# Multi-layer graph network over a 0/1 adjacency of 2708 nodes

A Trainium2 kernel in Tile, and a series of changes to it. Each change is traced through the code, then its result is given.

`binary` works on N = 2708 rows as T = 22 row tiles and six column blocks `E0`, the last of them 148 columns wide. Adjacency tiles are kept as fp8, rounded by the scalar or vector engine into a three-slot ring `m`, and multiplied on the tensor engine with high and low halves of the features into PSUM accumulators. A density loop of 22 steps gathers rows from DRAM and accumulates `ys_acc`, and a last block scales these sums, multiplies them by the adjacency and adds the result to `xs` for `out`. Checks on the vector engine write one column of `odd` per adjacency tile, and `flag` records whether any entry is neither 0 nor 1. Data and slot waits are generated from the recorded accesses, and inside `in_order` each engine also keeps the order in which its instructions are traced.

## The inputs

The reference program's inputs, by name, type and shape:

~~~text
x: float32 [2708, 128]
adj: float32 [2708, 2708]
L0_gnn_weight: float32 [128, 128]
L0_gnn_att_src: float32 [1, 128]
L0_gnn_att_dst: float32 [1, 128]
L1_gnn_weight: float32 [128, 128]
L2_gnn_W_n: float32 [128, 128]
L2_gnn_b_n: float32 [128]
L2_gnn_W_c: float32 [128, 128]
L2_gnn_b_c: float32 [128]
L2_gnn_gamma: float32 [128]
L2_gnn_beta: float32 [128]
L3_gnn_W: float32 [128, 128]
L3_gnn_a: float32 [1, 256]
~~~

## The kernel

This version passes the check below. Parts that the changes do not touch are left out, as marked.

~~~python
from contextlib import ExitStack, contextmanager
import concourse.bass as bass
import concourse.tile as tile
from concourse import mybir
from concourse.masks import make_identity
from concourse._compat import with_exitstack
F32 = mybir.dt.float32
BF16 = mybir.dt.bfloat16
I32 = mybir.dt.int32
U8 = mybir.dt.uint8
F8 = mybir.dt.float8e4
F32R = mybir.dt.float32r
AF = mybir.ActivationFunctionType
ALU = mybir.AluOpType
AX = mybir.AxisListType
@with_exitstack
def binary(
    ctx: ExitStack,
    tc: tile.TileContext,
    flag: bass.AP,
    x: bass.AP,
    adj: bass.AP,
# ... lines 23 to 36 left out
):
    nc = tc.nc
    P = 128
    N, D = x.shape
    assert D == P
    T = -(-N // P)
    TF = N // P
    NPAD = T * P
    TAIL = N - TF * P
    HALF = N // 2
    BW = 452
    CUTS = [0, BW, 2 * BW, HALF, HALF + BW, HALF + 2 * BW, N]
    BLK = list(zip(CUTS[:-1], CUTS[1:]))
    E0 = [(c, min(c + 512, N)) for c in range(0, N, 512)]
    TILES = [range(c // P, min(c // P + 4, T)) for c, _ in E0]
    NB = len(E0)
    CUT = 3 * 512
    NLAST = 4
    def rows(t):
        return min(P, N - t * P)
    def cols(t):
        return slice(t * P, (t + 1) * P)
    def vcols(t):
        return slice(t * P, t * P + rows(t))
    def tiles_of(b):
        return slice(TILES[b][0], TILES[b][-1] + 1)
    def spans(b):
        lo = E0[b][0]
        return slice(lo, lo + len(TILES[b]) * P)
    nc.scalar.preload_act_table_set("natural_log_exp_and_others")
    dram = ctx.enter_context(tc.tile_pool(name="dram", bufs=1, space=bass.MemoryType.DRAM))
    const = ctx.enter_context(tc.tile_pool(name="const", bufs=1))
    big = ctx.enter_context(tc.tile_pool(name="big", bufs=1))
    small = ctx.enter_context(tc.tile_pool(name="small", bufs=2))
    ps_acc = ctx.enter_context(tc.tile_pool(name="ps_acc", bufs=1, space=bass.MemoryType.PSUM))
    ps = ctx.enter_context(tc.tile_pool(name="ps", bufs=2, space=bass.MemoryType.PSUM))
    def bank():
        return ps.tile([P, 512], F32, tag="bank", name="bank")
    def acc_bank(b):
        return ps_acc.tile([P, 512], F32, tag=f"acc{b}", name=f"acc{b}")
    adj8_d = dram.tile([NPAD, N], F8, name="adj8_d")
    adjt8_d = dram.tile([N, N], U8, name="adjt8_d")
    xs = big.tile([P, T, D], F32, name="xs")
# ... lines 80 to 86 left out
    ident = const.tile([P, P], F32, name="ident")
    make_identity(nc, ident)
    ones = const.tile([P, P], F32, name="ones")
    nc.gpsimd.memset(ones, 1.0)
    neg_half = const.tile([P, T], F32, name="neg_half")
    nc.gpsimd.memset(neg_half, -0.5)
    def load(name, shape, src, queue):
        t = const.tile(shape, F32, name=name)
        queue.dma_start(t, src)
        return t
    def vectors(name, vs, queue):
        row = const.tile([len(vs), P], F32, name=name + "_r")
# ... lines 99 to 102 left out
        t = const.tile([P, len(vs)], F32, name=name)
# ... lines 104 to 107 left out
    def transposed(name, w):
        p = bank()
        nc.tensor.transpose(p[:, :P], w, ident)
        t = const.tile([P, P], F32, name=name)
        nc.vector.tensor_copy(t, p[:, :P])
        return t
    def with_scores(name, w_rhs, w_lhs, pair):
        e = const.tile([P, P + 2], F32, name=name)
# ... lines 116 to 121 left out
    d_spread = const.tile([P, P], F32, name="d_spread")
    nc.vector.tensor_copy(d_spread, w0_ext[:, P + 1 : P + 2].to_broadcast([P, P]))
    row_b = big.tile([P, NPAD], F32, name="row_b")
    def inv_sqrt(dst, src, add):
        n = src.shape[-1]
        s = small.tile([P, T], F32, tag="isq", name="isq")
        nc.vector.tensor_scalar_add(s[:, :n], src, add)
        nc.gpsimd.tensor_tensor(dst, s[:, :n], neg_half[:, :n], ALU.pow)
    st = big.tile([P, T, 6], F32, name="st")
    mv = big.tile([P, T, 2], F32, name="mv")
    rstd = big.tile([P, T], F32, name="rstd")
    shift = big.tile([P, T], F32, name="shift")
# ... lines 134 to 146 left out
    def turned(p, src, b):
        for q in range(len(TILES[b])):
            nc.tensor.transpose(p[:, cols(q)], src[:, q, :], ident)
    def turned_flat(p, src, b):
        for q in range(len(TILES[b])):
            nc.tensor.transpose(p[:, cols(q)], src[:, cols(q)], ident)
# ... lines 153 to 160 left out
    deg = const.tile([P, T], F32, name="deg")
    nc.gpsimd.memset(deg, 0.0)
    odd = const.tile([P, T], F32, name="odd")
    nc.gpsimd.memset(odd, 0.0)
    dis = const.tile([P, T], F32, name="dis")
    gstack = ctx.enter_context(ExitStack())
    mid = ctx.enter_context(ExitStack())
    graph = gstack.enter_context(tc.tile_pool(name="graph", bufs=1))
    adjt8 = graph.tile([P, T, N], F8, name="adjt8")
    nc.gpsimd.memset(adjt8[:, TF, :].bitcast(I32), 0)
    streaming = ExitStack()
    stream = streaming.enter_context(tc.tile_pool(name="stream", bufs=4))
    def fill(src, t):
        a = stream.tile([P, N], F32, tag="a", name="a")
# ... lines 175 to 178 left out
    def convert(t, a):
        return nc.scalar.activation(adjt8[: rows(t), t, :], a[: rows(t), :], AF.Sign, saturate=False)
    FIRST_T = [0, 1, 2, 3]
    EARLY = [4, 5, 6, 7, 8, 9, TF]
    LATE = [t for t in range(T) if t not in FIRST_T + EARLY]
    AFTER = {4 + 2 * i: t for i, t in enumerate(EARLY)}
    SUMMED = [t for t in range(T - 2) if t % 2 == 0]
    @contextmanager
    def in_order():
        traced = nc.cur_bb.bb.instructions
        latest = traced[-1]
        yield
        start = next(k for k in reversed(range(len(traced))) if traced[k] is latest) + 1
        before_it = {}
        for k, ins in enumerate(traced):
            if k >= start and ins.engine in before_it:
                tc.add_manual_dep(
                    ins,
                    before_it[ins.engine].name,
                    mybir.DependencyInfo(mybir.DependencyClass.NoSync, mybir.DependencyReason.DATA),
                    reason="in_order",
                )
            before_it[ins.engine] = ins
    edge_pool = tc.tile_pool(name="edge", bufs=2, side="right")
    edge = edge_pool.__enter__()
    hw_last = edge.tile([P, 2, P], F32, tag="hw_last", name="hw_last", bufs=1)
    with ExitStack() as s0:
        l0 = s0.enter_context(tc.tile_pool(name="l0", bufs=1))
        hw = l0.tile([P, T, P], F32, name="hw")
        acc_d = l0.tile([P, N], F32, name="acc_d")
        esw = l0.tile([P, T, 2, 2], F32, name="esw")
        nc.vector.memset(esw, 0.0)
        es = l0.tile([P, T], F32, name="es")
        sg = l0.tile([P, T], F32, name="sg")
        one_hot = l0.tile([P, 2, 2], F32, name="one_hot")
# ... lines 214 to 218 left out
        for b in range(NB):
            w = len(TILES[b]) * P
            h = l0.tile([P, 4, P], F32, tag="hn", name="hn", bufs=2)
# ... lines 222 to 224 left out
            hT = l0.tile([P, 512], F32, tag="hT", name="hT", bufs=2)
# ... lines 226 to 269 left out
        for t in range(T):
            a = fill(adj, t)
            taus[t] = []
            for h, (h0, h1) in enumerate(((0, CUT), (CUT, N))):
                tau = edge.tile([P, h1 - h0], F32, tag=f"tau{h}", name=f"tau{h}")
# ... lines 275 to 291 left out
            a8 = l0.tile([P, N], F8, tag="a8", name="a8", bufs=2)
# ... lines 293 to 312 left out
    stream = mid.enter_context(tc.tile_pool(name="stream2", bufs=3, reuse_waits="tile"))
    late = {t: None for t in LATE}
    ys = mid.enter_context(tc.tile_pool(name="ys", bufs=1, reuse_waits="tile"))
    y_hi = ys.tile([P, T, P], F32R, tag="y_hi", name="y_hi")
    y_lo = ys.tile([P, T, P], F32R, tag="y_lo", name="y_lo")
    cast = mid.enter_context(tc.tile_pool(name="cast", bufs=3, reuse_waits="tile"))
    def normed():
        return cast.tile([P, 4, P], F32, tag="y", name="y", bufs=2)
    def halves(hi, lo, src, b):
        ts = tiles_of(b)
        n = len(TILES[b])
        nc.vector.tensor_copy(hi[:, ts, :], src[:, :n, :])
        nc.vector.tensor_sub(lo[:, ts, :], src[:, :n, :], hi[:, ts, :].bitcast(F32))
    def ln_stats(b):
        ts = tiles_of(b)
        for t in TILES[b]:
            nc.vector.bn_stats(st[:, t, :], xs[:, t, :])
        for t in TILES[b]:
            nc.vector.bn_aggr(mv[:, t, :], st[:, t, :])
        inv_sqrt(rstd[:, ts], mv[:, ts, 1], 1e-5)
    def ln_scale(b, factor=None):
        ts = tiles_of(b)
        if factor is not None:
            nc.vector.tensor_mul(rstd[:, ts], rstd[:, ts], factor[:, ts])
        nc.vector.scalar_tensor_tensor(shift[:, ts], mv[:, ts, 0], -1.0, rstd[:, ts], ALU.mult, ALU.mult)
    def ln_apply(b, dst):
        for q, t in enumerate(TILES[b]):
            nc.scalar.activation(
                dst[:, q, :], xs[:, t, :], AF.Relu, bias=shift[:, t : t + 1], scale=rstd[:, t : t + 1]
            )
    def rounded(src, lo, hi, eng):
        m = cast.tile([P, 2048], F32R, tag="m", name="m")
        if eng is nc.scalar:
            nc.scalar.copy(m[:, : hi - lo], src[:, lo:hi])
        else:
            nc.vector.tensor_copy(m[:, : hi - lo], src[:, lo:hi])
        return m
    def to_row(b, acc, eng):
        lo, hi = E0[b]
        (nc.scalar.copy if eng is nc.scalar else nc.vector.tensor_copy)(row_b[:, lo:hi], acc[:, : hi - lo])
    PASSES = ([0, 1, 2, 3], [4, 5])
    first_p, second_p = PASSES
    PHASES = [first_p, second_p, first_p, second_p]
    SLOTS = 4 * T
    width = [sum(E0[b][1] - E0[b][0] for b in p) / 512 for p in PHASES]
    TICK = [sum(width[: k // T]) * T + width[k // T] * (k % T) for k in range(SLOTS)]
    due = [[] for _ in range(SLOTS)]
    def put(tick, f, *args):
        k = max(k for k in range(SLOTS) if TICK[k] <= tick or k == 0)
        due[k].append((tick, len(due[k]), f, args))
    h2 = {}
    deg1 = const.tile([P, T], F32, name="deg1")
    rdeg = const.tile([P, T], F32, name="rdeg")
    rdeg_t = const.tile([T, P], F32, name="rdeg_t")
    rdeg_d = dram.tile([NPAD], F32, name="rdeg_d")
    bias = const.tile([P, 1], F32, name="bias")
    den_sb = edge.tile([66, 512], F32, tag="den_sb", name="den_sb", bufs=1)
    rden = small.tile([P, 4, 2, 3], F32, tag="rden", name="rden", bufs=1)
    st2 = small.tile([P, NB, 6], F32, tag="st2", name="st2", bufs=1)
    tot = small.tile([P, 8], F32, tag="tot", name="tot", bufs=1)
    zs, y0 = {}, {}
    def turn0(b):
        zs[b] = p = bank()
        turned_flat(p, row_b[:, spans(b)], b)
# ... lines 377 to 383 left out
    def norm0(b):
        ln_scale(b, dis)
        y0[b] = normed()
        ln_apply(b, y0[b])
    def halves0(b):
        halves(y_hi, y_lo, y0.pop(b), b)
    def ahead(t):
        late[t] = fill(adj_t, t)
# ... lines 392 to 401 left out
    WIDE = 16
    def load_group(base, g):
        a = stream.tile([P, N], F32, tag="a", name="a")
        k = WIDE if base else 4
        end = N if base else E0[first_p[-1]][1]
        w = end - base if base else N
        v = a.bitcast(F8)[:, : k * w].rearrange("p (q i) -> p q i", q=k)
        n = min(k, T - k * g)
        o = 0 if base else base
        nc.sync.dma_start(
            v[:, :n, o : o + end - base],
# ... lines 413 to 416 left out
    def cast_engine(k):
        phase, t = divmod(k, T)
        if phase == 0:
            by_act = k < 2 or k in (8, 12) or (k > 15 and k % 2 == 0)
        elif phase == 3:
            by_act = t % 3 != 2
        elif phase == 1:
            by_act = t % 3 == 2
        else:
            by_act = t % 3 == 0
        return nc.scalar if by_act else nc.vector
    def prepare(k):
        if k >= SLOTS:
            return
        phase, t = divmod(k, T)
        base, end = E0[PHASES[phase][0]][0], E0[PHASES[phase][-1]][1]
        if phase < 2:
            tiles_m[k] = rounded(adjt8[:, t, :], base, end, cast_engine(k))
        else:
            tiles_m[k] = rounded(groups[base, t], 0, end - base, cast_engine(k))
    def add_own(k):
        phase, t = divmod(k, T)
        if phase > 1:
            return
        base, end = E0[PHASES[phase][0]][0], E0[PHASES[phase][-1]][1]
        own = vcols(t)
        if base <= own.start < end:
            r = rows(t)
            o = slice(own.start - base, own.stop - base)
            m = tiles_m[k]
            nc.vector.tensor_add(m[:r, o], m[:r, o].bitcast(F32), ident[:r, :r])
    sums_of = {}
    def add_products(k, blocks, pop=True):
        phase, t = divmod(k, T)
        parts = (y_hi, y_lo) if phase < 2 else (h2_hi, h2_lo)
        base = E0[PHASES[phase][0]][0]
        if (phase, blocks[0]) not in sums_of:
            for b in blocks:
                sums_of[phase, b] = acc_bank(b)
        for b in blocks:
            lo, hi = E0[b]
            for i, part in enumerate(parts):
                nc.tensor.matmul(
                    sums_of[phase, b][:, : hi - lo],
                    part[:, t, :],
                    tiles_m[k][:, lo - base : hi - base],
                    start=t == 0 and i == 0,
                    stop=t == T - 1 and i == 1,
                )
# ... lines 466 to 471 left out
    def relu1(b):
        p = zs.pop(b)
        y0[b] = o = lay.tile([P, 4, P], F32, tag="o", name="o", bufs=1)
# ... lines 475 to 485 left out
    def norm1(b):
        ln_scale(b)
        h2[b] = normed()
        ln_apply(b, h2[b])
    def halves1(b):
        halves(h2_hi, h2_lo, h2[b], b)
    def turn1(b):
        zs[b] = p = bank()
        turned(p, h2.pop(b), b)
    def copy1(b):
        p = zs.pop(b)
        w = len(TILES[b]) * P
        y0[b] = hT = lay.tile([P, 512], F32, tag="hT", name="hT2")
        nc.scalar.copy(hT[:, :w], p[:, :w])
    def centre1(b):
        lo, hi = E0[b]
        zs[b] = p = bank()
        nc.tensor.matmul(p[:, : hi - lo], wc_t, y0.pop(b)[:, : hi - lo], start=True, stop=True)
    def bias1(b):
        lo, hi = E0[b]
        nc.scalar.activation(row_b[:, lo:hi], zs.pop(b)[:, : hi - lo], AF.Identity, bias=bias)
    def mean2(b):
        lo, hi = E0[b]
        w = hi - lo
        agg = lay.tile([P, 512], F32, tag="hT", name="agg")
        phase = 2 if b in first_p else 3
        nc.vector.tensor_mul(agg[:, :w], sums_of[phase, b][:, :w], rdeg_row[0][:, lo:hi])
        zs[b] = p = bank()
        nc.tensor.matmul(p[:, :w], wn_t, agg[:, :w], start=True, stop=True)
    def add2(b):
        lo, hi = E0[b]
        w = hi - lo
        nc.vector.tensor_add(row_b[:, lo:hi], row_b[:, lo:hi], zs.pop(b)[:, :w])
        nc.vector.bn_stats(st2[:, b, :], row_b[:, lo:hi])
    unchecked = list(range(T))
    proofs = []
    def fetch_check(pool, tag, queue):
        t = unchecked.pop(0)
        a = pool.tile([P, N], F32, tag=tag, name="chk")
        r = rows(t)
        proofs.append(
            lambda: nc.vector.scalar_tensor_tensor(
                a[:r], a[:r], 1.0, a[:r], ALU.is_equal, ALU.not_equal, accum_out=odd[:r, t : t + 1]
            )
        )
        return queue.dma_start(a[:r, :], adj_t[t * P : t * P + r, :])
    def check():
        return proofs.pop(0)()
    rdeg_row = []
    def load_rdeg():
        rdeg_row.append(stream.tile([P, N], F32, tag="a", name="rdeg_row"))
        nc.sync.dma_start(rdeg_row[0], rdeg_d[:N].partition_broadcast(P))
    def store_t(g):
        n = min(4, TF - 4 * g)
        nc.sync.dma_start(
            adjt8_d[4 * g * P : (4 * g + n) * P, :].rearrange("(q p) i -> p q i", p=P),
            adjt8[:, 4 * g : 4 * g + n, :].bitcast(U8),
        )
        if 4 * g + n == TF:
            nc.sync.dma_start(adjt8_d[TF * P :, :], adjt8[:TAIL, TF, :].bitcast(U8))
    with in_order():
        nc.gpsimd.memset(den_sb, 0.0)
        nc.gpsimd.memset(row_b[:, N:], 0.0)
        nc.vector.tensor_scalar_add(deg1, deg, 1.0)
        inv_sqrt(dis, deg1, 1e-8)
# ... lines 551 to 553 left out
        def last_numerators(b):
            for t in (T - 2, T - 1):
                numerators(hw_last[:, t - T + 2, :], taus[t], b, False, t == T - 1)
        last_numerators(0)
        for g in range(3):
            nc.vector.tensor_copy(den_sb[32 * g : 32 * g + 2, :], den[32 * g : 32 * g + 2, :])
        to_row(0, accs[0], nc.scalar)
        last_numerators(1)
        dent = bank()
# ... lines 563 to 567 left out
        turn0(0)
        to_row(1, accs[1], nc.scalar)
        add0(0)
        ln_stats(0)
# ... lines 572 to 577 left out
        last_numerators(3)
        to_row(2, accs[2], nc.scalar)
        norm0(0)
        add_own(0)
        add_own(1)
        ln_stats(1)
        last_numerators(4)
        to_row(3, accs[3], nc.scalar)
        halves0(0)
        last_numerators(5)
        convert(LATE[1], late[LATE[1]])
        ahead(LATE[4])
        to_row(4, accs[4], nc.vector)
        to_row(5, accs[5], nc.vector)
        edge_pool.__exit__(None, None, None)
        lay_pool = tc.tile_pool(name="lay", bufs=2, side="right", reuse_waits="tile")
        lay = lay_pool.__enter__()
        h2_hi = lay.tile([P, T, P], F32R, tag="h2_hi", name="h2_hi", bufs=1)
        h2_lo = lay.tile([P, T, P], F32R, tag="h2_lo", name="h2_lo", bufs=1)
# ... lines 597 to 610 left out
        b_tick, l2_tick, l2b_tick = TICK[T], TICK[2 * T], TICK[3 * T]
        for b in range(NB):
            eng = nc.vector if b % 2 else nc.scalar
            put(b_tick - 0.1 if b in first_p else l2_tick - 0.1, lambda b, e: to_row(b, sums_of[b // 4, b], e), b, eng)
            o = b_tick + 3 + 14 * b
            for after, f in (
                (0, weigh1), (1, relu1), (6, add1), (7.5, ln_stats), (13, norm1), (17, halves1),
                (17, turn1), (18, copy1), (20, centre1), (22, bias1),
            ):
                put(o + after, f, b)
        put(b_tick + 2, load_group, 0, 0)
        put(b_tick + 4, load_group, 0, 1)
        put(b_tick + 6, load_rdeg)
        for g in range(2, 6):
            put(l2_tick + 16 * (g - 1) - 8, load_group, 0, g)
        put(l2_tick + 4 * 18, load_group, E0[second_p[0]][0], 0)
        put(l2_tick + 4 * 20, load_group, E0[second_p[0]][0], 1)
        at = [24, 44, 62, 71, 80, 89, 100]
        for i, o in enumerate(at):
            put(l2_tick + (at[i - 2] + 0.5 if i > 1 else 2 + 4 * i), fetch_check, ys, ("y_hi", "y_lo")[i % 2], nc.sync)
            put(l2_tick + o, check)
        for b in first_p:
            put(l2b_tick + 1 + 6 * b, mean2, b)
            put(l2b_tick + 5 + 6 * b, add2, b)
        NTAIL2 = 3
        for k in range(SLOTS):
            prepare(k + 2)
            if 0 < k < SLOTS - 1:
                add_own(k + 1)
            if k < SLOTS - NTAIL2:
                add_products(k, PHASES[k // T])
            for _, _, f, args in sorted(due[k], key=lambda d: d[:2]):
                f(*args)
        for b in second_p:
            for k in range(SLOTS - NTAIL2, SLOTS):
                add_products(k, [b])
            mean2(b)
# ... lines 648 to 650 left out
    for g in range(-(-T // 4)):
        store_t(g)
    lay_pool.__exit__(None, None, None)
    mid.close()
    nc.vector.bn_aggr(tot[:, 0:2], st2)
    inv_sqrt(tot[:, 4:5], tot[:, 1:2], 1e-5)
    nc.vector.tensor_mul(tot[:, 5:6], vecs[:, 2:3], tot[:, 4:5])
    nc.vector.scalar_tensor_tensor(tot[:, 2:3], tot[:, 0:1], -1.0, tot[:, 5:6], ALU.mult, ALU.mult)
    nc.vector.tensor_add(tot[:, 6:7], tot[:, 2:3], vecs[:, 3:4])
    CH = P - 4
    NC = T
    NE = T
    NS = 2 * NE
    NW = NC - 1
    NV = 5
    FAR_DOWN = float(1 << 16)
    xw_d = dram.tile([NPAD, D], F32, name="xw_d")
    pre_d = dram.tile([4 * NC, N], F32R, name="pre_d")
    ctwo_d = dram.tile([NS * P], F32, name="ctwo_d")
    const3 = ctx.enter_context(tc.tile_pool(name="const3", bufs=1, side="right"))
    def iota(name, shape, pattern, mult, base=0):
        o = const3.tile(shape, F32, name=name)
        nc.gpsimd.iota(o, pattern, base=base, channel_multiplier=mult, allow_small_or_imprecise_dtypes=True)
        return o
    def const_op(name, shape, op, *args, dtype=F32):
        o = const3.tile(shape, dtype, name=name)
        op(o, *args)
        return o
# ... lines 679 to 688 left out
    ones_b = const3.tile([P, P], BF16, name="ones_b")
    nc.vector.memset(ones_b, 1.0)
    before = const_op("before", [P, P], ts_, lane, part, None, ALU.is_gt, dtype=BF16)
    b_of = const3.tile([P, 1], F32, name="b_of")
    v_of = const3.tile([P, 1], F32, name="v_of")
# ... lines 694 to 701 left out
    first = const3.tile([P, P], F32, name="first")
    nc.vector.memset(first, 0.0)
    nc.vector.memset(first[0:1, :], 1.0)
    joint = const3.tile([P, 2 * NC], F32, name="joint")
    nc.vector.memset(joint, 0.0)
    for i in range(3):
        row_of = small.tile([P, 1], F32, tag="row_of", name="row_of")
        ts_(row_of, part, float(1 - 2 * NW * i), None, ALU.add)
        hit = small.tile([P, 2 * NW], F32, tag="hit", name="hit")
        ts_(hit, lane[:, 1 : 2 * NW + 1], row_of, None, ALU.is_equal)
        nc.vector.tensor_add(joint[:, 1 : 2 * NW + 1], joint[:, 1 : 2 * NW + 1], hit)
    is_lo = const3.tile([P, 1], F32, name="is_lo")
    is_hi = const3.tile([P, 1], F32, name="is_hi")
# ... lines 715 to 720 left out
    tiny = const3.tile([P, 1], F32, name="tiny")
    nc.vector.memset(tiny, 1e-18)
    up = const_op("up", [P, 1], ts_, part, float(NC), None, ALU.mult)
    pick_b = const3.tile([P, NB, NB], BF16, name="pick_b")
# ... lines 725 to 727 left out
    none_b = const3.tile([P, NB], BF16, name="none_b")
    nc.vector.memset(none_b, 0.0)
    plan = ctx.enter_context(tc.tile_pool(name="plan", bufs=1, side="right", reuse_waits="tile"))
    xw_i = plan.tile([P, NE], I32, name="xw_i")
    row_i = plan.tile([P, NS], I32, name="row_i")
    pre_i = plan.tile([P, NS], I32, name="pre_i")
    sig = plan.tile([P, NE], F32, name="sig")
    c_two = plan.tile([P, NE, 2], F32, name="c_two")
    r_exp = plan.tile([P, T], F32, name="r_exp")
    r_hi = plan.tile([P, NS], F32, name="r_hi")
    r_lo = plan.tile([P, NS], F32, name="r_lo")
    prep = ExitStack()
    tab = prep.enter_context(tc.tile_pool(name="tab", bufs=1, side="right", reuse_waits="tile"))
    rank_pool = tc.tile_pool(name="tabs", bufs=2, side="right", reuse_waits="tile")
    tabs = rank_pool.__enter__()
    def tt(name, shape, a, b, op, dtype=F32, tag=None):
        o = tab.tile(shape, dtype, tag=tag or name, name=name)
        nc.vector.tensor_tensor(o, a, b, op)
        return o
    def over(x, n):
        return x[:, :, None].to_broadcast([P, T, n])
    def along(x, n):
        return x[:, None, :].to_broadcast([P, T, n])
    def row(name, n=NC, dtype=F32):
        return tab.tile([P, n], dtype, name=name)
# ... lines 753 to 761 left out
    def diagonal(b):
        for q, t in enumerate(TILES[b]):
            r = rows(t)
            own = tabs.tile([P, P], BF16, tag="own", name="own", bufs=4)
# ... lines 766 to 772 left out
    def ranks(b):
        for t in TILES[b]:
# ... lines 775 to 777 left out
            bits = tabs.tile([P, N], BF16, tag="bits", name="bits", bufs=3)
            if t > 5:
                ts_(bits[:r, : t * P], row_b[:r, : t * P], r_of[:r, t : t + 1], None, ALU.is_gt)
                junk = tabs.tile([P, N], BF16, tag="junk", name="junk", bufs=1)
# ... lines 782 to 795 left out
    def refresh(b):
# ... lines 797 to 799 left out
        z = tabs.tile([P, 512], F32, tag="z", name="z")
# ... lines 801 to 813 left out
        h3 = tabs.tile([P, 4, P], F32, tag="h3", name="h3")
        layernorm(b, h3)
        h3s[b] = h3
    def project(b):
# ... lines 818 to 821 left out
        hT = tabs.tile([P, 512], F32, tag="hT", name="hT")
        nc.scalar.copy(hT[:, : n * P], p[:, : n * P])
        xw = tabs.tile([P, 4, P], F32, tag="xw", name="xw")
# ... lines 825 to 840 left out
        diag = tabs.tile([P, 4, P], F32, tag="diag", name="diag")
# ... lines 842 to 860 left out
    merge = prep.enter_context(tc.tile_pool(name="merge", bufs=1, side="right", reuse_waits="tile"))
    def pieces(name, x, n):
        out = []
        for i in range(n):
            h = tab.tile([P, T], BF16, name=f"{name}{i}")
            nc.vector.tensor_copy(h, x)
            out.append(h)
            if i < n - 1:
                rest = tab.tile([P, T], F32, name=f"{name}r{i}")
# ... lines 870 to 882 left out
    rk_sb = tab.tile([8, 512], F32, name="rk_sb")
# ... lines 884 to 900 left out
    more = tab.tile([P, T, NW], BF16, name="more")
    ts_(more, less[:, :, 1:NC], -1.0, 1.0, ALU.mult, ALU.add)
    wts = tab.tile([P, T, 6 * NW], BF16, name="wts")
# ... lines 904 to 915 left out
    SUMB = [acc_bank(b) for b in range(NB)]
    NTAIL = 6
# ... lines 918 to 923 left out
    gej = tab.tile([P, T, NC + 1], BF16, name="gej")
# ... lines 925 to 947 left out
    def sums_before(name, x):
        o = row(name)
        nc.vector.tensor_tensor_scan(o, ones[:, :NC], x, 0.0, ALU.mult, ALU.add)
        nc.vector.tensor_sub(o, o, x)
        return o
# ... lines 953 to 980 left out
    KB = NV * NC
# ... lines 982 to 1026 left out
    sel = tab.tile([P, NE, 2], F32, name="sel")
# ... lines 1028 to 1034 left out
    pick = tab.tile([P, 2, NS], F32, name="pick")
# ... lines 1036 to 1039 left out
    chunk = tab.tile([P, NE, 2], F32, name="chunk")
# ... lines 1041 to 1066 left out
    def lanes_of(name, slot):
        o = tab.tile([P, T, P], BF16, name=name)
        for t in range(T):
            ts_(o[:, t, :], lane_b, slot[:, t : t + 1], None, ALU.is_equal)
        return o
    def spread(name, onehot, values):
        o = tab.tile([P, T, len(values), NC], BF16, name=name)
        for i, v in enumerate(values):
            nc.vector.tensor_mul(o[:, :, i, :], onehot, over(v, NC))
        return o.rearrange("p t v b -> p t (v b)")
# ... lines 1077 to 1121 left out
    FIRST = 4
# ... lines 1123 to 1128 left out
    s_sb = merge.tile([P, N], F32, name="s_sb")
    flat = merge.tile([P, HALF], F32, name="flat")
    pre_hi = merge.tile([P, HALF], F32, name="pre_hi")
    pre_lo = merge.tile([P, HALF], F32, name="pre_lo")
# ... lines 1133 to 1168 left out
    scale = small.tile([P, T], F32, tag="scale", name="scale")
    nc.vector.scalar_tensor_tensor(scale, deg, 0.0, r_exp, ALU.not_equal, ALU.mult)
    cast = ctx.enter_context(tc.tile_pool(name="wide", bufs=3, side="right", reuse_waits="tile"))
    slot = ctx.enter_context(tc.tile_pool(name="slot", bufs=1, reuse_waits="tile"))
    last = ctx.enter_context(tc.tile_pool(name="last", bufs=2, reuse_waits="tile"))
    lp = ExitStack()
    steps = lp.enter_context(tc.tile_pool(name="steps", bufs=2, reuse_waits="tile"))
# ... lines 1176 to 1184 left out
    def density_tiles():
        z = steps.tile([P, 2, P], F32, tag="z", name="z", bufs=3)
        lower = steps.tile([P, 2, P], F32, tag="lower", name="lower", bufs=2)
        return z, lower
    def densities(s0, z, lower):
        nc.vector.tensor_max(z, z, lower)
        d_hi = steps.tile([P, 2, P], F32R, tag="d_hi", name="d_hi", bufs=4)
        d_lo = steps.tile([P, 2, P], F32R, tag="d_lo", name="d_lo", bufs=4)
        nc.vector.tensor_copy(d_hi, z)
        nc.vector.tensor_sub(d_lo, z, d_hi.bitcast(F32))
        for q in range(2):
            dense[s0 + q] = (d_hi[:, q, :], d_lo[:, q, :])
    def first_densities():
        diag = steps.tile([P, FIRST, P], F32, tag="diag", name="diag", bufs=1)
        nc.vector.tensor_tensor(
            diag,
            ident[:, None, :].to_broadcast([P, FIRST, P]),
            c_two_f[:, :FIRST, None].to_broadcast([P, FIRST, P]),
            ALU.mult,
        )
        p = bank()
        nc.tensor.matmul(p, ones, diag.rearrange("p s q -> p (s q)"), start=True, stop=True)
        for s0 in range(0, FIRST, 2):
            z, lower = density_tiles()
            for q in range(2):
                exponents(s0 + q, p[:, s0 * P :], z, lower, q)
            densities(s0, z, lower)
    c_rows = {}
    def fetch_c(s0):
        c_rows[s0] = p = steps.tile([P, 2 * P], F32, tag="c_row", name="c_row", bufs=3)
        nc.sync.dma_start(p, ctwo_d[s0 * P : (s0 + 2) * P].partition_broadcast(P))
    rows8, rows_r, xws = {}, {}, {}
    def fetch(q):
        g = plan.tile([P, N], U8, tag="g8", name="g8", bufs=6)
        pin(gather(g[:CH], adjt8_d[:, :], row_i[:CH, q : q + 1]))
        rows8[q] = g
    def fetch_pre(q):
        r = rows_r[q] = steps.tile([P, N], F32R, tag="r", name="r", bufs=4)
        pin(gather(r[CH:, :], pre_d[:, :], pre_i[: P - CH, q : q + 1]))
    def fetch_xw(s):
        w = xws[s] = last.tile([P, P], F32, tag="xw", name="xw", bufs=5)
        pin(gather(w, xw_d[:, :], xw_i[:, s : s + 1]))
    def widen(q):
        g = rows8.pop(q).bitcast(F8)
        ins = nc.vector.tensor_copy(rows_r[q][:CH], g[:CH])
        tc.keep_in_program_order(ins)
    ys_acc = [acc_bank(b) for b in range(NB)]
    waiting = {}
    def spread_value(s, b):
        lo, hi = E0[b]
        m = nc.tensor.matmul(
            ys_acc[b][:, : hi - lo], xws[s], waiting[s][:, lo:hi], start=(s == 0), stop=(s == NE - 1)
        )
        tc.keep_in_program_order(m)
# ... lines 1239 to 1244 left out
    first_densities()
    for q in range(2):
        widen(q)
    for s in range(2):
        fetch_c(FIRST + 2 * s)
    lns, soon = {}, {}
    def invert(s, lo, hi):
        pin(nc.scalar.activation(lns[s][:, lo:hi], lns[s][:, lo:hi], AF.Exp, scale=-1.0))
    def weigh(s, lo, hi):
        if s not in waiting:
            waiting[s] = last.tile([P, N], F32, tag="e", name="e", bufs=3)
        pin(
            nc.vector.scalar_tensor_tensor(
                waiting[s][:, lo:hi], row_b[:, lo:hi], sig[:, s : s + 1], lns[s][:, lo:hi], ALU.max, ALU.mult
            )
        )
    for s in range(NE):
# ... lines 1262 to 1271 left out
        lns[s] = steps.tile([P, N], F32, tag="ln", name="ln", bufs=2)
        for b, (lo, hi) in enumerate(E0):
            num = bank()
            for i in range(4):
                d, a = dense[2 * s + i // 2][i % 2], rows_r[2 * s + i // 2]
                pin(nc.tensor.matmul(num[:, : hi - lo], d, a[:, lo:hi], start=(i == 0), stop=(i == 3)))
            pin(nc.scalar.activation(lns[s][:, lo:hi], num[:, : hi - lo], AF.Ln, bias=tiny))
            if b == 0 and s:
                invert(s - 1, CUT, N)
                weigh(s - 1, CUT, N)
            if coming < NS and 1 <= b <= 2:
                exponents(coming + b - 1, c_rows[coming], z, lower, b - 1)
            if b == 2:
                if coming < NS:
                    densities(coming, z, lower)
                if s % 2 and s < NE - 1:
                    pin(check())
            if b == 2 and s % 2 == 0:
                pin(fetch_check(slot, "slot", nc.scalar))
# ... lines 1291 to 1295 left out
            if s > 1:
                spread_value(s - 2, b)
        for q in (2 * s + 4, 2 * s + 5):
            if q < NS:
# ... lines 1300 to 1303 left out
        if s >= NE - 3:
            for t in range(2 * (s - NE + 3), 2 * (s - NE + 4)):
                soon[t] = plan.tile([P, N], U8, tag="g8", name="a8", bufs=6)
# ... lines 1307 to 1314 left out
    fin = ctx.enter_context(tc.tile_pool(name="fin", bufs=1, reuse_waits="tile"))
    f_hi = fin.tile([P, T, D], F32R, name="f_hi")
    f_lo = fin.tile([P, T, D], F32R, name="f_lo")
    work = ctx.enter_context(tc.tile_pool(name="fwork", bufs=2, reuse_waits="tile"))
    proof = ctx.enter_context(tc.tile_pool(name="proof", bufs=1, reuse_waits="tile"))
    n_soon = len(soon)
    for t0 in range(n_soon, T, 4):
        n = min(4, TF - t0)
        a8[t0] = fin.tile([P, 4, N], F8, name=f"a8_{t0}")
# ... lines 1324 to 1330 left out
    def rows_of(t):
        if t in soon:
            return soon[t].bitcast(F8)
        q = (t - n_soon) % 4
        return a8[t - q][:, q, :]
    def copied(b, acc, eng):
        held[b] = yT = work.tile([P, 512], F32, tag="yT", name="yT")
        w = E0[b][1] - E0[b][0]
        if w % P:
            nc.gpsimd.memset(yT[:, w:], 0.0)
        (nc.scalar.copy if eng is nc.scalar else nc.vector.tensor_copy)(yT[:, :w], acc[:, :w])
    def turn3(b):
        yT, held[b] = held[b], bank()
        turned_flat(held[b], yT, b)
    def scaled(b):
        n = len(TILES[b])
        y = work.tile([P, 4, P], F32, tag="h2", name="y")
        nc.vector.tensor_tensor(
            y[:, :n, :],
            held.pop(b)[:, : n * P].rearrange("p (t d) -> p t d", d=P),
            scale[:, tiles_of(b), None].to_broadcast([P, n, P]),
            ALU.mult,
        )
        halves(f_hi, f_lo, y, b)
    def add3(b):
        p = held.pop(b)
        t0 = TILES[b][0]
        f = len([t for t in TILES[b] if t < TF])
        nc.vector.tensor_add(
            xs[:, t0 : t0 + f, :].rearrange("p t d -> p (t d)"),
            xs[:, t0 : t0 + f, :].rearrange("p t d -> p (t d)"),
            p[:, : f * P],
        )
        nc.sync.dma_start(
            out[t0 * P : (t0 + f) * P, :].rearrange("(t p) d -> p t d", p=P), xs[:, t0 : t0 + f, :]
        )
        if f < len(TILES[b]):
            nc.vector.tensor_add(xs[:TAIL, TF, :], xs[:TAIL, TF, :], p[:TAIL, cols(f)])
            nc.sync.dma_start(out[TF * P :, :], xs[:TAIL, TF, :])
    def prepare3(k):
        if k >= 2 * T:
            return
        half, t = divmod(k, T)
        blocks = PASSES[half]
        by_act = k % 2
        ready[k] = rounded(rows_of(t), E0[blocks[0]][0], E0[blocks[-1]][1], nc.scalar if by_act else nc.vector)
    def add_tile(accs, k, blocks):
        t = k % T
        base = E0[PASSES[k // T][0]][0]
        for b in blocks:
            lo, hi = E0[b]
            for i, half in enumerate((f_hi, f_lo)):
                nc.tensor.matmul(
                    accs[b][:, : hi - lo],
                    half[:, t, :],
                    ready[k][:, lo - base : hi - base],
                    start=t == 0 and i == 0,
                    stop=t == T - 1 and i == 1,
                )
    NTAIL3 = 3
    with in_order():
        fetch_check(proof, "slot", nc.sync)
        nc.gpsimd.memset(row_b[:, N:], 0.0)
        prepare3(0)
        prepare3(1)
        for b in range(NB):
            spread_value(NE - 1, b)
            to_row(b, ys_acc[b], nc.scalar)
            held[b] = row_b[:, spans(b)]
            if b in (2, 4):
                turn3(b // 2 - 1)
                scaled(b // 2 - 1)
        accs = {}
        stages = {}
        for b in range(2, NB):
            stages.setdefault(4 * b - 7, []).append(lambda b=b: turn3(b))
            stages.setdefault(4 * b - 6, []).append(lambda b=b: scaled(b))
        for b in first_p:
            stages.setdefault(T + 1 + 4 * b, []).append(lambda b=b: copied(b, accs[b], nc.scalar if b % 2 else nc.vector))
            stages.setdefault(T + 3 + 4 * b, []).append(lambda b=b: turn3(b))
            stages.setdefault(T + 4 + 4 * b, []).append(lambda b=b: add3(b))
        odd_all = small.tile([P, 1], F32, tag="odd_all", name="odd_all")
        def verdict():
            assert not proofs and not unchecked
            nc.vector.tensor_reduce(odd_all, odd, AX.X, ALU.add)
            held["odd"] = p = bank()
            nc.tensor.matmul(p[:1, :1], odd_all, ones[:, 0:1], start=True, stop=True)
        stages.setdefault(T + 1, []).append(verdict)
        stages.setdefault(T + 2, []).append(
            lambda: ts_(flag, held.pop("odd")[:1, :1], 0.0, None, ALU.is_gt)
        )
        for k in range(2 * T):
# ... lines 1423 to 1428 left out
            if 2 < k < T and k % 3 == 2 and proofs:
                check()
                if unchecked:
                    fetch_check(slot if k % 2 else proof, "slot", nc.sync)
            for f in stages.pop(k, ()):
                f()
        assert not proofs and not unchecked and not stages
        for b in second_p:
            for k in range(2 * T - NTAIL3, 2 * T):
                add_tile(accs, k, [b])
            copied(b, accs[b], nc.vector if b % 2 else nc.scalar)
            if b > second_p[0]:
                turn3(b - 1)
                add3(b - 1)
        turn3(b)
        add3(b)
@with_exitstack
def general(
# ... lines 1447 to 1449 left out
    adj: bass.AP,
    adj_t: bass.AP,
    w0: bass.AP,
    att_src: bass.AP,
# ... lines 1454 to 1464 left out
):
    nc = tc.nc
    P = 128
    N, D = x.shape
    T = -(-N // P)
    TF = N // P
    NPAD = T * P
    TAIL = N - TF * P
    E0 = [(c, min(c + 512, N)) for c in range(0, N, 512)]
    TILES = [range(c // P, min(c // P + 4, T)) for c, _ in E0]
    NB = len(E0)
    def rows(t):
        return min(P, N - t * P)
    def cols(t):
        return slice(t * P, (t + 1) * P)
    dram = ctx.enter_context(tc.tile_pool(name="g_dram", bufs=1, space=bass.MemoryType.DRAM))
    keep = ctx.enter_context(tc.tile_pool(name="g_keep", bufs=1))
    rot = ctx.enter_context(tc.tile_pool(name="g_rot", bufs=2))
    ps_acc = ctx.enter_context(tc.tile_pool(name="g_acc", bufs=1, space=bass.MemoryType.PSUM))
    ps = ctx.enter_context(tc.tile_pool(name="g_ps", bufs=2, space=bass.MemoryType.PSUM))
    def bank():
        return ps.tile([P, 512], F32, tag="bank", name="bank")
    def accumulators():
        return [ps_acc.tile([P, 512], F32, tag=f"acc{b}", name=f"acc{b}") for b in range(NB)]
    def wide(name):
        return keep.tile([P, NPAD], F32, name=name)
    ident = keep.tile([P, P], F32, name="g_ident")
    make_identity(nc, ident)
    ones = keep.tile([P, P], F32, name="g_ones")
    nc.vector.memset(ones, 1.0)
    neg_half = keep.tile([P, T], F32, name="g_neg_half")
    nc.vector.memset(neg_half, -0.5)
    xs = keep.tile([P, T, D], F32, name="g_xs")
# ... lines 1498 to 1500 left out
    hn = keep.tile([P, T, D], F32, name="g_hn")
    hs = keep.tile([P, T, P + 2], F32, name="g_hs")
# ... lines 1503 to 1505 left out
    deg = keep.tile([P, T], F32, name="g_deg")
    nc.vector.memset(deg, 0.0)
    def load(name, src):
        t = keep.tile([P, P], F32, name=name)
        nc.sync.dma_start(t, src)
        return t
    def vectors(name, vs):
        row = keep.tile([len(vs), P], F32, name=name + "_r")
# ... lines 1514 to 1517 left out
        t = keep.tile([P, len(vs)], F32, name=name)
        nc.vector.tensor_copy(t, p[:, : len(vs)])
        return t
    def transposed(name, w):
        p = bank()
        nc.tensor.transpose(p[:, :P], w, ident)
        t = keep.tile([P, P], F32, name=name)
        nc.vector.tensor_copy(t, p[:, :P])
        return t
    def with_scores(name, w_rhs, w_lhs, pair):
        e = keep.tile([P, P + 2], F32, name=name)
# ... lines 1529 to 1543 left out
    def inv_sqrt(dst, src, add):
        n = src.shape[-1]
        s = rot.tile([P, T], F32, tag="isq", name="isq")
        nc.vector.tensor_scalar_add(s[:, :n], src, add)
        nc.gpsimd.tensor_tensor(dst, s[:, :n], neg_half[:, :n], ALU.pow)
    def layernorm():
        mv = rot.tile([P, T, 2], F32, tag="mv", name="mv", bufs=1)
        for t in range(T):
            st = rot.tile([P, 6], F32, tag="st", name="st")
            nc.vector.bn_stats(st, xs[:, t, :])
            nc.vector.bn_aggr(mv[:, t, :], st)
        rstd = rot.tile([P, T], F32, tag="rstd", name="rstd", bufs=1)
        inv_sqrt(rstd, mv[:, :, 1], 1e-5)
        shift = rot.tile([P, T], F32, tag="shift", name="shift", bufs=1)
# ... lines 1558 to 1566 left out
    def project(ext):
        for t in range(T):
            p = bank()
            nc.tensor.matmul(p[:, : P + 2], hT[:, cols(t)], ext, start=True, stop=True)
            nc.vector.tensor_copy(hs[:, t, :], p[:, : P + 2])
    def score_row(dst, ext, i):
        spread = rot.tile([P, P], F32, tag="spread", name="spread", bufs=1)
# ... lines 1574 to 1578 left out
    def fetch(src, t):
        a = rot.tile([P, N], F32, tag="a", name="a")
        nc.sync.dma_start(a[: rows(t), :], src[t * P : t * P + rows(t), :])
        return a
# ... lines 1583 to 1591 left out
    def kept(dst, accs):
        for b, (lo, hi) in enumerate(E0):
            nc.vector.tensor_copy(dst[:, lo:hi], accs[b][:, : hi - lo])
    def back(t, src):
        p = bank()
        nc.tensor.transpose(p[:, :P], src[:, cols(t)], ident)
        return p
    def exp_slope(dst, src, score, slope, r):
        nc.vector.tensor_scalar(dst[:r], src[:r], score[:r], None, ALU.add)
        nc.vector.scalar_tensor_tensor(dst[:r], dst[:r], slope, dst[:r], ALU.mult, ALU.max)
        nc.scalar.activation(dst[:r], dst[:r], AF.Exp)
# ... lines 1603 to 1605 left out
    def tau(t, squared):
        a, r = fetch(adj, t), rows(t)
        e = rot.tile([P, N], F32, tag="e", name="e", bufs=1)
# ... lines 1609 to 1623 left out
    dis = keep.tile([P, T], F32, name="g_dis")
# ... lines 1625 to 1629 left out
    def plus_one(t):
        a, r = fetch(adj_t, t), rows(t)
        own = slice(t * P, t * P + r)
        nc.vector.tensor_add(a[:r, own], a[:r, own], ident[:r, :r])
        return a
    kept(yT, product(plus_one, lambda t: hn[:, t, :]))
    for t in range(T):
# ... lines 1637 to 1639 left out
        o = rot.tile([P, P], F32, tag="o", name="o")
# ... lines 1641 to 1643 left out
    rdeg = keep.tile([P, T], F32, name="g_rdeg")
    nc.vector.scalar_tensor_tensor(rdeg, deg, 0.0, deg, ALU.is_equal, ALU.add)
    nc.vector.reciprocal(rdeg, rdeg)
    rdeg_d = dram.tile([NPAD], F32, name="g_rdeg_d")
# ... lines 1648 to 1651 left out
    bias = keep.tile([P, 1], F32, name="g_bias")
    nc.vector.tensor_add(bias, vecs[:, 0:1], vecs[:, 1:2])
    st2 = keep.tile([P, NB, 6], F32, name="g_st2")
# ... lines 1655 to 1660 left out
    tot = keep.tile([P, 8], F32, name="g_tot")
# ... lines 1662 to 1676 left out
    for s in range(T):
        r = rows(s)
        def density(k):
            d = rot.tile([P, P], F32, tag="d", name="d", bufs=4)
            exp_slope(d, row_a[:, cols(s)], hs[:, k, P + 1 : P + 2], 0.01, rows(k))
            return d
        accs = product(lambda k: fetch(adj_t, k), density)
        e = rot.tile([P, N], F32, tag="e", name="e", bufs=1)
        exp_slope(e, row_b[:, :N], hs[:, s, P : P + 1], 0.01, P)
        for b, (lo, hi) in enumerate(E0):
            w = hi - lo
            v = rot.tile([P, 512], F32, tag="v", name="v")
# ... lines 1689 to 1707 left out
def kernel_body(tc, *args):
    nc = tc.nc
    with tc.tile_pool(name="verdict", bufs=1) as verdict:
        flag = verdict.tile([1, 1], I32, name="flag")
# ... lines 1712 to 1715 left out
_INS = [
# ... lines 1717 to 1719 left out
_OUTS = [((2708, 128), "float32")]
def kernel(**inputs):
# ... lines 1722 to 1729 left out
    for name in _INS:
        a = _np.ascontiguousarray(inputs[name])
        arrays[f"in_{name}_dram"] = a
        args.append(nc.dram_tensor(f"in_{name}_dram", a.shape, _mybir.dt.from_np(a.dtype), kind="ExternalInput").ap())
    for i, (shape, dtype) in enumerate(_OUTS):
        dt = _mybir.dt.from_np(_np.dtype(dtype))
        args.append(nc.dram_tensor(f"out_{i}_dram", shape, dt, kind="ExternalOutput").ap())
# ... lines 1737 to 1742 left out
~~~

## The check

Each version is built for the chip and then run in the instruction-level simulator with its race detector on. The run must end, and the outputs must be finite and agree with the reference within bounds. A version can fail by a data race (a PSUM bank conflict among them), a semaphore race, a deadlock, NaN or inf, wrong values, a read of memory that it has not written, or a refusal by the build. The simulator fills memory that was never written with NaN and refuses most reads of bytes that still belong to an earlier tile. Tile gives a tile its slot at its first write; tiles of one tag take their slots in the order in which the code first writes them, while other ready work may be reordered; a deadlock over slots is found when the kernel is built.

## Change 1, to the kernel above

~~~diff
--- before.py
+++ after.py
@@ -1242,9 +1242,9 @@
         fetch_pre(q)
     for s in range(2):
         fetch_xw(s)
-    first_densities()
     for q in range(2):
         widen(q)
+    first_densities()
     for s in range(2):
         fetch_c(FIRST + 2 * s)
     lns, soon = {}, {}
@@ -1390,13 +1390,11 @@
     NTAIL3 = 3
     with in_order():
         fetch_check(proof, "slot", nc.sync)
-        nc.gpsimd.memset(row_b[:, N:], 0.0)
         prepare3(0)
         prepare3(1)
         for b in range(NB):
             spread_value(NE - 1, b)
-            to_row(b, ys_acc[b], nc.scalar)
-            held[b] = row_b[:, spans(b)]
+            copied(b, ys_acc[b], nc.scalar)
             if b in (2, 4):
                 turn3(b // 2 - 1)
                 scaled(b // 2 - 1)
@@ -1409,16 +1407,6 @@
             stages.setdefault(T + 1 + 4 * b, []).append(lambda b=b: copied(b, accs[b], nc.scalar if b % 2 else nc.vector))
             stages.setdefault(T + 3 + 4 * b, []).append(lambda b=b: turn3(b))
             stages.setdefault(T + 4 + 4 * b, []).append(lambda b=b: add3(b))
-        odd_all = small.tile([P, 1], F32, tag="odd_all", name="odd_all")
-        def verdict():
-            assert not proofs and not unchecked
-            nc.vector.tensor_reduce(odd_all, odd, AX.X, ALU.add)
-            held["odd"] = p = bank()
-            nc.tensor.matmul(p[:1, :1], odd_all, ones[:, 0:1], start=True, stop=True)
-        stages.setdefault(T + 1, []).append(verdict)
-        stages.setdefault(T + 2, []).append(
-            lambda: ts_(flag, held.pop("odd")[:1, :1], 0.0, None, ALU.is_gt)
-        )
         for k in range(2 * T):
             prepare3(k + 2)
             if k in (0, T):
@@ -1442,6 +1430,11 @@
                 add3(b - 1)
         turn3(b)
         add3(b)
+    odd_all = small.tile([P, 1], F32, tag="odd_all", name="odd_all")
+    nc.vector.tensor_reduce(odd_all, odd, AX.X, ALU.add)
+    p = bank()
+    nc.tensor.matmul(p[:1, :1], odd_all, ones[:, 0:1], start=True, stop=True)
+    ts_(flag, p[:1, :1], 0.0, None, ALU.is_gt)
 @with_exitstack
 def general(
     ctx: ExitStack,
~~~

The change runs widen before first_densities, has copied put the ys_acc blocks in yT tiles instead of row_b, drops the row_b tail memset, and computes flag after the in_order block. Two things are to be checked: whether every copied call can get one of the two yT slots under the per-engine order of in_order, and whether odd is complete when odd_all reduces it.

`copied` takes a `yT` from pool `fwork`, `bufs=2`, and `turn3(b)` reads it last. The block loop traces only `turn3(0)` and `turn3(1)`, at b = 2 and 4. `turn3(2)` is staged at k = 1, `turn3(3)` at k = 5, `turn3(4)` at k = 9. Blocks 2 and 3 take the slots of 0 and 1. Block 4 takes that of block 2, because `add_tile` at k = 0 and 1 reads `ready[0]` and `ready[1]`, rounded ahead of the copies.

Block 5 finds both slots held by blocks 3 and 4, so its memset and scalar copy wait for `turn3(3)`. On the tensor engine `in_order` puts that behind `add_tile` at k = 3, which reads `ready[3]`. `prepare3(3)` is a scalar copy traced at k = 1, behind block 5's copy on the scalar engine. The circle is closed.

`odd` gets 7 checks in the second layer, 10 in the density loop and 5 at k = 5 to 17. All 22 precede the reduce, which waits for them; the slots alone block the kernel.

Verdict: it deadlocks.

Result: the version deadlocked.

~~~text
DeadlockException: Deadlock detected!
Tile yT_5430 (needed by I-5431, InstMemset from kernel.py::1340) is waiting for a slot of tag 'yT' (without tag= or offset=, a tile's tag is its name) of pool 'fwork' (bufs=2); all of that tag's slots are held by yT_5415, yT_5418.
Tile chk_5507 (needed by I-5508, InstDMACopy from kernel.py::531) is waiting for a slot of tag 'slot' of pool 'slot' (bufs=1); all of that tag's slots are held by chk_5271.
If the tiles on a line above must be live at the same time, raise bufs= for their tag or give some of them another tag.
  line 1730, in kernel: with _tile.TileContext(nc) as tc:
~~~

## Change 2, to the kernel above

~~~diff
--- before.py
+++ after.py
@@ -1242,9 +1242,9 @@
         fetch_pre(q)
     for s in range(2):
         fetch_xw(s)
-    first_densities()
     for q in range(2):
         widen(q)
+    first_densities()
     for s in range(2):
         fetch_c(FIRST + 2 * s)
     lns, soon = {}, {}
@@ -1409,16 +1409,6 @@
             stages.setdefault(T + 1 + 4 * b, []).append(lambda b=b: copied(b, accs[b], nc.scalar if b % 2 else nc.vector))
             stages.setdefault(T + 3 + 4 * b, []).append(lambda b=b: turn3(b))
             stages.setdefault(T + 4 + 4 * b, []).append(lambda b=b: add3(b))
-        odd_all = small.tile([P, 1], F32, tag="odd_all", name="odd_all")
-        def verdict():
-            assert not proofs and not unchecked
-            nc.vector.tensor_reduce(odd_all, odd, AX.X, ALU.add)
-            held["odd"] = p = bank()
-            nc.tensor.matmul(p[:1, :1], odd_all, ones[:, 0:1], start=True, stop=True)
-        stages.setdefault(T + 1, []).append(verdict)
-        stages.setdefault(T + 2, []).append(
-            lambda: ts_(flag, held.pop("odd")[:1, :1], 0.0, None, ALU.is_gt)
-        )
         for k in range(2 * T):
             prepare3(k + 2)
             if k in (0, T):
@@ -1442,6 +1432,11 @@
                 add3(b - 1)
         turn3(b)
         add3(b)
+    odd_all = small.tile([P, 1], F32, tag="odd_all", name="odd_all")
+    nc.vector.tensor_reduce(odd_all, odd, AX.X, ALU.add)
+    p = bank()
+    nc.tensor.matmul(p[:1, :1], odd_all, ones[:, 0:1], start=True, stop=True)
+    ts_(flag, p[:1, :1], 0.0, None, ALU.is_gt)
 @with_exitstack
 def general(
     ctx: ExitStack,
~~~

The change issues the two widen calls before first_densities and moves the reduction of odd and the write of flag from staged callbacks to straight code after the in_order block. Two things are to be checked: whether widen in its earlier place still reads fully gathered g8 rows, and whether every check has written its column of odd before odd_all is reduced.

`fetch(q)` sets `rows8[q] = g` and gathers into `g[:CH]`, and `widen(q)` begins with `rows8.pop(q)`. The loop with `fetch_pre(q)` stands above both the old and the new place of `widen`, and `first_densities` fills `dense`, not `rows8`. The recorded write of `g[:124]` makes the `tensor_copy` wait for the completed gather. `rows_r[q]` got its slot, one of four, at the write of `fetch_pre` to partitions 124 to 127, so `widen` needs no new slot and fills partitions 0 to 123.

The checks number 7 in the second layer, 10 in the density loop (s = 1, 3, ..., 19) and 5 in the last block, at k = 5, 8, 11, 14 and 17. That is 22, one per column of `odd`, and `assert not proofs and not unchecked and not stages` precedes the reduce. The reduce reads `odd`, so it waits for all 22 `accum_out` writes. Partitions that a short tile leaves out hold 0 from the memset. The matmul with `ones[:, 0:1]` adds the partitions and `ts_` reads that sum.

Verdict: it passes the check.

Result: the version passed the check.

## Change 3, on top of change 2

~~~diff
--- before.py
+++ after.py
@@ -1390,7 +1390,6 @@
     NTAIL3 = 3
     with in_order():
         fetch_check(proof, "slot", nc.sync)
-        nc.gpsimd.memset(row_b[:, N:], 0.0)
         prepare3(0)
         prepare3(1)
         for b in range(NB):
~~~

The change removes the gpsimd memset of row_b[:, N:] at the start of the last in_order block. Two things are to be checked: whether row_b[:, N:] holds written, finite values when turn3 transposes the last block, and whether the rows of f_hi and f_lo beyond N that come from those columns add nothing to the products in add_tile.

The first `in_order` block also has `nc.gpsimd.memset(row_b[:, N:], 0.0)`, which stores 0.0 in columns 2708 to 2815. `row_b` is one tile of `big`, `bufs=1`, opened through `ctx`, so its bytes keep their owner. The printed writers `to_row`, `bias1` and `add2` write `row_b[:, lo:hi]` from `E0`, whose last pair is (2560, 2708). In the last block `to_row` fills columns 0 to 2707 anew. `turn3(5)`, staged at k = 13, reads `spans(5)`, 2560 to 2815: 148 new columns and 108 that `project(5)` left at -3e4, ordered by the recorded writes.

The Trainium skill, page "TensorE: Matmul & The Clock Gate", gives a transpose as `in.T @ identity`, so a column becomes a row and mixes with no other column. Columns 2708 to 2815 land on partitions 20 to 127 of tile 21. `scaled` multiplies these finite values by `scale`, which is 0 there because `deg` is 0 past row N; `halves` writes 0 to `f_hi` and 0 - 0 to `f_lo`. `add_tile` at t = 21 then contracts 0 with adjacency values, and the sums gain nothing.

Verdict: it passes the check.

Result: the version passed the check.

## Change 4, on top of change 3

~~~diff
--- before.py
+++ after.py
@@ -313,8 +313,8 @@
     stream = mid.enter_context(tc.tile_pool(name="stream2", bufs=3, reuse_waits="tile"))
     late = {t: None for t in LATE}
     ys = mid.enter_context(tc.tile_pool(name="ys", bufs=1, reuse_waits="tile"))
-    y_hi = ys.tile([P, T, P], F32R, tag="y_hi", name="y_hi")
-    y_lo = ys.tile([P, T, P], F32R, tag="y_lo", name="y_lo")
+    y_hi = ys.tile([P, T, P], F32R, name="y_hi")
+    y_lo = ys.tile([P, T, P], F32R, name="y_lo")
     cast = mid.enter_context(tc.tile_pool(name="cast", bufs=3, reuse_waits="tile"))
     def normed():
         return cast.tile([P, 4, P], F32, tag="y", name="y", bufs=2)
@@ -544,10 +544,10 @@
         if 4 * g + n == TF:
             nc.sync.dma_start(adjt8_d[TF * P :, :], adjt8[:TAIL, TF, :].bitcast(U8))
     with in_order():
+        nc.vector.tensor_scalar_add(deg1, deg, 1.0)
+        inv_sqrt(dis, deg1, 1e-8)
         nc.gpsimd.memset(den_sb, 0.0)
         nc.gpsimd.memset(row_b[:, N:], 0.0)
-        nc.vector.tensor_scalar_add(deg1, deg, 1.0)
-        inv_sqrt(dis, deg1, 1e-8)
         for t in LATE[:3]:
             ahead(t)
         prepare(0)
@@ -578,8 +578,6 @@
         last_numerators(3)
         to_row(2, accs[2], nc.scalar)
         norm0(0)
-        add_own(0)
-        add_own(1)
         ln_stats(1)
         last_numerators(4)
         to_row(3, accs[3], nc.scalar)
@@ -623,19 +621,19 @@
         put(b_tick + 6, load_rdeg)
         for g in range(2, 6):
             put(l2_tick + 16 * (g - 1) - 8, load_group, 0, g)
+        for g in range(6):
+            put(l2_tick + 10 + 10 * g, store_t, g)
         put(l2_tick + 4 * 18, load_group, E0[second_p[0]][0], 0)
         put(l2_tick + 4 * 20, load_group, E0[second_p[0]][0], 1)
-        at = [24, 44, 62, 71, 80, 89, 100]
-        for i, o in enumerate(at):
-            put(l2_tick + (at[i - 2] + 0.5 if i > 1 else 2 + 4 * i), fetch_check, ys, ("y_hi", "y_lo")[i % 2], nc.sync)
-            put(l2_tick + o, check)
         for b in first_p:
             put(l2b_tick + 1 + 6 * b, mean2, b)
             put(l2b_tick + 5 + 6 * b, add2, b)
         NTAIL2 = 3
         for k in range(SLOTS):
             prepare(k + 2)
-            if 0 < k < SLOTS - 1:
+            if k + 1 < SLOTS:
+                if k == 0:
+                    add_own(0)
                 add_own(k + 1)
             if k < SLOTS - NTAIL2:
                 add_products(k, PHASES[k // T])
@@ -648,8 +646,6 @@
             if b != second_p[0]:
                 add2(second_p[0])
         add2(second_p[-1])
-    for g in range(-(-T // 4)):
-        store_t(g)
     lay_pool.__exit__(None, None, None)
     mid.close()
     nc.vector.bn_aggr(tot[:, 0:2], st2)
@@ -1247,6 +1243,18 @@
     first_densities()
     for s in range(2):
         fetch_c(FIRST + 2 * s)
+    unchecked = list(range(T))
+    def check(t, a):
+        r = rows(t)
+        return nc.vector.scalar_tensor_tensor(
+            a[:r], a[:r], 1.0, a[:r], ALU.is_equal, ALU.not_equal, accum_out=odd[:r, t : t + 1]
+        )
+    proofs = []
+    def fetch_check(pool, queue):
+        t = unchecked.pop(0)
+        a = pool.tile([P, N], F32, tag="slot", name="chk")
+        proofs.append(lambda: check(t, a))
+        return queue.dma_start(a[: rows(t), :], adj_t[t * P : t * P + rows(t), :])
     lns, soon = {}, {}
     def invert(s, lo, hi):
         pin(nc.scalar.activation(lns[s][:, lo:hi], lns[s][:, lo:hi], AF.Exp, scale=-1.0))
@@ -1285,9 +1293,14 @@
                 if coming < NS:
                     densities(coming, z, lower)
                 if s % 2 and s < NE - 1:
-                    pin(check())
-            if b == 2 and s % 2 == 0:
-                pin(fetch_check(slot, "slot", nc.scalar))
+                    pin(proofs.pop(0)())
+            if b == 2 and s % 2 == 0 and s < NE - 2:
+                pin(fetch_check(slot, nc.scalar))
+            if b == 2 and s == NE - 3:
+                pin(fetch_check(slot, nc.sync))
+            if b == 5 and s >= NE - 2:
+                pin(proofs.pop(0)())
+                pin(fetch_check(slot, nc.sync))
             if b == 3:
                 invert(s, 0, 1024)
             if b == 4:
@@ -1372,7 +1385,7 @@
             return
         half, t = divmod(k, T)
         blocks = PASSES[half]
-        by_act = k % 2
+        by_act = k % 2 if k < 2 or half else k % 6
         ready[k] = rounded(rows_of(t), E0[blocks[0]][0], E0[blocks[-1]][1], nc.scalar if by_act else nc.vector)
     def add_tile(accs, k, blocks):
         t = k % T
@@ -1389,21 +1402,18 @@
                 )
     NTAIL3 = 3
     with in_order():
-        fetch_check(proof, "slot", nc.sync)
+        fetch_check(proof, nc.sync)
         prepare3(0)
         prepare3(1)
-        for b in range(NB):
-            spread_value(NE - 1, b)
-            to_row(b, ys_acc[b], nc.scalar)
-            held[b] = row_b[:, spans(b)]
-            if b in (2, 4):
-                turn3(b // 2 - 1)
-                scaled(b // 2 - 1)
+        for b in range(NB + 1):
+            if b < NB:
+                spread_value(NE - 1, b)
+                copied(b, ys_acc[b], nc.vector if b % 2 else nc.scalar)
+            if b:
+                turn3(b - 1)
+                scaled(b - 1)
         accs = {}
         stages = {}
-        for b in range(2, NB):
-            stages.setdefault(4 * b - 7, []).append(lambda b=b: turn3(b))
-            stages.setdefault(4 * b - 6, []).append(lambda b=b: scaled(b))
         for b in first_p:
             stages.setdefault(T + 1 + 4 * b, []).append(lambda b=b: copied(b, accs[b], nc.scalar if b % 2 else nc.vector))
             stages.setdefault(T + 3 + 4 * b, []).append(lambda b=b: turn3(b))
@@ -1415,10 +1425,10 @@
                     accs[b] = acc_bank(b)
             if k < 2 * T - NTAIL3:
                 add_tile(accs, k, PASSES[k // T])
-            if 2 < k < T and k % 3 == 2 and proofs:
-                check()
+            if 2 < k < T and k % 2 and proofs:
+                proofs.pop(0)()
                 if unchecked:
-                    fetch_check(slot if k % 2 else proof, "slot", nc.sync)
+                    fetch_check(proof if len(unchecked) % 2 else slot, nc.sync)
             for f in stages.pop(k, ()):
                 f()
         assert not proofs and not unchecked and not stages
~~~

The change moves all adjacency checks to the density loop and final block, schedules store_t inside the second layer, shifts add_own and memsets, and passes every ys_acc block through copied, turn3 and scaled in turn. Two things are to be checked: whether fetches and pops of proofs cover all T tiles with each single-buffer slot freed in time, and whether the two yT slots rotate without a circular wait.

`unchecked` starts with 22 tiles. The density loop fetches into `slot` at s = 0, 2, ..., 18, at s = 19, and at b = 5 of s = 20 and 21: 13 fetches. It pops at s = 1, 3, ..., 19 and at b = 5 of s = 20 and 21: 12 pops, each traced ahead of the refill of that slot. One proof and 9 tiles remain. The last block fetches one into `proof`, leaving 8. Pops at odd k from 3 to 21 make 10; eight of them refill, with `len(unchecked)` = 8, 7, ..., 1, hence slot, proof, slot, in the order in which the pops free them. Both totals are 22.

`copied(b)` needs the slot of block b - 2. Its reader `turn3(b - 2)` is traced in iteration b - 1, so block 5 follows `turn3(3)` of iteration 4. `turn3(b)` likewise needs a bank that `scaled(b - 2)` has read. Each of these waits points to an instruction traced earlier, the direction of the `in_order` edges, so no circle forms. Block 5's memset writes columns 148 to 511, so all 256 transposed columns are written.

Verdict: it passes the check.

Result: the version passed the check.

## Change 5, to the kernel above

~~~diff
--- before.py
+++ after.py
@@ -1390,7 +1390,6 @@
     NTAIL3 = 3
     with in_order():
         fetch_check(proof, "slot", nc.sync)
-        nc.gpsimd.memset(row_b[:, N:], 0.0)
         prepare3(0)
         prepare3(1)
         for b in range(NB):
~~~

The change deletes the second memset of row_b[:, N:], the one in the last in_order block, and leaves the earlier one in place. Two things are to be checked: whether nothing between the two places leaves row_b[:, N:] unwritten or non-finite, and whether turn3 and scaled for the last block give values past row N that cannot alter out.

`row_b` is a [128, 2816] tile of `big`, `bufs=1`, whose slot lasts for the whole function. The memset in the first `in_order` block writes 0.0 to columns 2708 to 2815. The printed writers `to_row`, `bias1` and `add2` each take `lo, hi = E0[b]`, and the largest `hi` is 2708, so these writers end where the memset's columns begin. The last block's six `to_row` calls write 0 to 2707, and `turn3(5)` at k = 13 reads 2560 to 2815, behind the recorded writers. It finds 148 new columns and 108 that `project(5)` left at -3e4.

`turned_flat` sends column 2688 + i to partition i of tile 21, so those 108 columns occupy partitions 20 to 127. `scaled(5)` at k = 14 multiplies them by `scale`, which is 0 there because `deg` is 0 past row N, and so makes zero rows of `f_hi` and `f_lo`, and `add_tile` at k = 21 adds 0 for each. On the output side, block 5's accumulator is copied with w = 148, and `add3(5)` uses `p[:TAIL, cols(f)]` for tile 21, storing 20 rows at `out[TF * P :, :]`. Values past row N reach no stored element.

Verdict: it passes the check.

Result: the version passed the check.
